# Building the fast path's row-to-edge mask from a centre and a half-width, with an fp16 intermediate

A Trainium2 kernel in raw Bass, reviewed for correctness before it was run.

## The reference

~~~python
import numpy as np
import jax
import jax.numpy as jnp
def _softmax(x, axis=-1):
    return jax.nn.softmax(x, axis=axis)
def _gelu(x):
    return jax.nn.gelu(x, approximate=True)
def _silu(x):
    return jax.nn.silu(x)
def _sigmoid(x):
    return jax.nn.sigmoid(x)
def _layernorm(x, axis=-1, eps=1e-05):
    m = jnp.mean(x, axis=axis, keepdims=True)
    v = jnp.var(x, axis=axis, keepdims=True)
    return (x - m) / jnp.sqrt(v + eps)
def _scatter_add(tgt, idx, src, axis=0):
    return tgt.at[idx].add(src)
def _segment_sum(src, seg, n):
    return jax.ops.segment_sum(src, seg, n)
kernel_name = 'mk_adj_preln_d2_adj_r2_505a44'
def setup_inputs(seed: int=0):
    np.random.seed(seed)
    _w = jnp.asarray
    def _rec_inputs():
        import jax
        import jax.numpy as jnp
        _gk = jax.random.key(seed)
        x = -0.0002928 + 1 * jax.random.normal(jax.random.fold_in(_gk, 1), (4096, 256), jnp.float32)
        _a = jax.random.bernoulli(jax.random.fold_in(_gk, 2), 0.000976562, (4096, 4096))
        _af = _a.astype(jnp.float32)
        adj = _af
        return (x, adj)
    x, adj = _rec_inputs()
    def _L0_gnn_setup():
        import jax, jax.numpy as jnp
        import numpy as np
        N = 4096
        D_IN = 256
        D_OUT = 256
        NEG_BIG = -9000000000000000.0
        key = jax.random.key(seed)
        kx, ka, kw, kb, kn, ke = jax.random.split(key, 6)
        x = jax.random.normal(kx, (N, D_IN), dtype=jnp.float32)
        adj = (jax.random.uniform(ka, (N, N)) > 0.9).astype(jnp.float32)
        stdv = 1.0 / np.sqrt(D_OUT)
        weight = jax.random.uniform(kw, (D_IN, D_OUT), minval=-stdv, maxval=stdv, dtype=jnp.float32)
        bias = jax.random.uniform(kb, (D_OUT,), minval=-stdv, maxval=stdv, dtype=jnp.float32)
        node_w = jax.random.uniform(kn, (D_IN, 1), minval=-1.0, maxval=1.0, dtype=jnp.float32)
        stdv_e = 1.0 / np.sqrt(D_IN)
        edge_w = jax.random.uniform(ke, (D_IN, D_IN), minval=-stdv_e, maxval=stdv_e, dtype=jnp.float32)
        return {'x': x, 'adj': adj, 'weight': weight, 'bias': bias, 'node_w': node_w, 'edge_w': edge_w}
    _L0_gnn_all = _L0_gnn_setup()
    _L0_gnn_in = {k: v for k, v in _L0_gnn_all.items() if k in ('weight', 'bias', 'node_w', 'edge_w')}
    del _L0_gnn_all
    def _L1_gnn_setup():
        import jax, jax.numpy as jnp
        import numpy as np
        KAPPA = -1.0
        EPS = 1e-10
        N, D_IN, D_OUT = (4096, 256, 256)
        def _artan_k(x):
            sc = np.sqrt(-KAPPA)
            return jnp.arctanh(jnp.clip(sc * x, -1.0 + 1e-07, 1.0 - 1e-07)) / sc
        def _tan_k(x):
            sc = np.sqrt(-KAPPA)
            return jnp.tanh(sc * x) / sc
        def _clamp_abs(x, eps=EPS):
            return jnp.where(x >= 0, 1.0, -1.0) * jnp.maximum(jnp.abs(x), eps)
        def _norm(x):
            return jnp.sqrt(jnp.maximum(jnp.sum(x * x, axis=-1, keepdims=True), EPS * EPS))
        def mobius_matvec(W, x):
            x_norm = _norm(x)
            mx = x @ W
            mx_norm = _norm(mx)
            res = _tan_k(mx_norm / x_norm * _artan_k(x_norm)) * (mx / mx_norm)
            return jnp.where(mx_norm <= EPS, 0.0, res)
        def mobius_scalar_mul(r, x):
            x_norm = _norm(x)
            return _tan_k(r * _artan_k(x_norm)) * (x / x_norm)
        def weighted_midpoint_lincomb(A, X):
            gamma = jnp.maximum(2.0 / (1.0 + KAPPA * jnp.sum(X * X, axis=-1, keepdims=True)), 1e-15)
            denom = _clamp_abs(A @ (gamma - 1.0))
            nom = A @ (gamma * X)
            two_mean = nom / denom
            sq = jnp.sum(two_mean * two_mean, axis=-1, keepdims=True)
            a_mean = two_mean / (1.0 + jnp.sqrt(jnp.maximum(1.0 + KAPPA * sq, EPS)))
            alpha = jnp.sum(A, axis=-1, keepdims=True)
            return mobius_scalar_mul(alpha, a_mean)
        def logmap0(x):
            xn = _norm(x)
            return _artan_k(xn) * x / xn
        def expmap0(u):
            un = _norm(u)
            return _tan_k(un) * u / un
        key = jax.random.key(seed)
        k1, k2, k3 = jax.random.split(key, 3)
        X = jax.random.normal(k1, (N, D_IN), dtype=jnp.float32) * 0.001
        A_hat = jax.random.uniform(k2, (N, N), dtype=jnp.float32) / N
        W = jax.random.normal(k3, (D_IN, D_OUT), dtype=jnp.float32) * 0.01
        return {'X': X, 'A_hat': A_hat, 'W': W}
    _L1_gnn_all = _L1_gnn_setup()
    _L1_gnn_in = {k: v for k, v in _L1_gnn_all.items() if k in ('W',)}
    del _L1_gnn_all
    return {'x': x, 'adj': adj, 'L0_gnn_weight': _L0_gnn_in['weight'], 'L0_gnn_bias': _L0_gnn_in['bias'], 'L0_gnn_node_w': _L0_gnn_in['node_w'], 'L0_gnn_edge_w': _L0_gnn_in['edge_w'], 'L1_gnn_W': _L1_gnn_in['W']}
def reference(x, adj, L0_gnn_weight, L0_gnn_bias, L0_gnn_node_w, L0_gnn_edge_w, L1_gnn_W):
    import jax
    import jax.numpy as jnp
    def _L0_gnn_ref(x, adj, weight, bias, node_w, edge_w):
        import jax, jax.numpy as jnp
        import numpy as np
        N = 4096
        D_IN = 256
        D_OUT = 256
        NEG_BIG = -9000000000000000.0
        node_att = jax.nn.softmax(x @ node_w, axis=0)
        h = x @ edge_w
        e = h @ h.T
        e = jnp.where(adj > 0, e, NEG_BIG)
        edge_att = jax.nn.softmax(e, axis=1)
        combined_att = node_att * edge_att
        support = x @ weight
        output = adj * combined_att @ support
        return output + bias
    def _L1_gnn_ref(X, A_hat, W):
        import jax, jax.numpy as jnp
        import numpy as np
        KAPPA = -1.0
        EPS = 1e-10
        N, D_IN, D_OUT = (4096, 256, 256)
        def _artan_k(x):
            sc = np.sqrt(-KAPPA)
            return jnp.arctanh(jnp.clip(sc * x, -1.0 + 1e-07, 1.0 - 1e-07)) / sc
        def _tan_k(x):
            sc = np.sqrt(-KAPPA)
            return jnp.tanh(sc * x) / sc
        def _clamp_abs(x, eps=EPS):
            return jnp.where(x >= 0, 1.0, -1.0) * jnp.maximum(jnp.abs(x), eps)
        def _norm(x):
            return jnp.sqrt(jnp.maximum(jnp.sum(x * x, axis=-1, keepdims=True), EPS * EPS))
        def mobius_matvec(W, x):
            x_norm = _norm(x)
            mx = x @ W
            mx_norm = _norm(mx)
            res = _tan_k(mx_norm / x_norm * _artan_k(x_norm)) * (mx / mx_norm)
            return jnp.where(mx_norm <= EPS, 0.0, res)
        def mobius_scalar_mul(r, x):
            x_norm = _norm(x)
            return _tan_k(r * _artan_k(x_norm)) * (x / x_norm)
        def weighted_midpoint_lincomb(A, X):
            gamma = jnp.maximum(2.0 / (1.0 + KAPPA * jnp.sum(X * X, axis=-1, keepdims=True)), 1e-15)
            denom = _clamp_abs(A @ (gamma - 1.0))
            nom = A @ (gamma * X)
            two_mean = nom / denom
            sq = jnp.sum(two_mean * two_mean, axis=-1, keepdims=True)
            a_mean = two_mean / (1.0 + jnp.sqrt(jnp.maximum(1.0 + KAPPA * sq, EPS)))
            alpha = jnp.sum(A, axis=-1, keepdims=True)
            return mobius_scalar_mul(alpha, a_mean)
        def logmap0(x):
            xn = _norm(x)
            return _artan_k(xn) * x / xn
        def expmap0(u):
            un = _norm(u)
            return _tan_k(un) * u / un
        XW = mobius_matvec(W, X)
        AXW = weighted_midpoint_lincomb(A_hat, XW)
        return expmap0(jax.nn.relu(logmap0(AXW)))
    h = jnp.maximum(_layernorm(x, axis=-1), 0.0)
    x = x + _L0_gnn_ref(h, adj, L0_gnn_weight, L0_gnn_bias, L0_gnn_node_w, L0_gnn_edge_w)
    h = jnp.maximum(_layernorm(x, axis=-1), 0.0)
    x = x + _L1_gnn_ref(h, adj, L1_gnn_W)
    return x
_drawn_inputs = setup_inputs
def setup_inputs(seed=0):
    import zlib
    import numpy as np
    out = dict(_drawn_inputs(seed))
    spreads = {}
    factors = {'L0_gnn_weight': 8.0, 'L0_gnn_node_w': 8.0, 'L0_gnn_edge_w': 8.0}
    for name, (base, spread) in spreads.items():
        noise = np.random.default_rng([zlib.crc32(name.encode()), seed]).standard_normal(out[name].shape)
        drawn = base * np.exp(spread * noise) if base else spread * noise
        out[name] = jnp.asarray(drawn.astype(out[name].dtype))
    for name, factor in factors.items():
        out[name] = (out[name] * factor).astype(out[name].dtype)
    return out
~~~

## The kernel before

This version passed the check below.

Parts that the change does not touch are left out, as marked.

~~~python
import math
from contextlib import ExitStack
import concourse.bass as bass
from concourse import mybir
P = 128
ALU = mybir.AluOpType
ACT = mybir.ActivationFunctionType
F32 = mybir.dt.float32
BF16 = mybir.dt.bfloat16
F16 = mybir.dt.float16
I32 = mybir.dt.int32
AX = mybir.AxisListType.X
RMAX = bass.bass_isa.ReduceOp.max
RADD = bass.bass_isa.ReduceOp.add
LN_EPS = 1e-5
EPS = 1e-10
CLIP = 1.0 - 1e-7
CLIP32 = 1.0 - 2.0 ** -23
ATCLIP = 0.5 * math.log((1.0 + CLIP32) / (1.0 - CLIP32))
NEG_BIG = -9000000000000000.0
GB = 4
SLOTS = 16
BPW = 3
TILES = 5
MAIN = 4
OCT = 8
SPILL = 2
def gnn_program(nc, x, adj, weight, bias, node_w, edge_w, W1, out):
    N, D = x.shape
    NB = N // P
    NG = NB // GB
    assert NG % 2 == 0 and NG >= 4
    KD = D // P
    DY = D + 1
    DYP = DY + 3
    CH = 512
    NCH = N // CH
    WORK = 30240
    P0_AT = 25600
    KEY = 256
    BITS = N // KEY
    UNITS = 2
    HALVES = 4
    UW = N // UNITS
    GT = GB * TILES
    EW = TILES * P
    EXP = 127 + 8
    MASK = -(1 << 23)
    TPC = CH // P
    table_h = nc.dram_tensor("table_h", [N, D], F32, kind="Internal").ap()
    table_y = nc.dram_tensor("table_y", [N, DYP], F32, kind="Internal").ap()
    rows = lambda t: t.rearrange("(b p) d -> p b d", p=P)
    x_r, out_r, th_r, ty_r = rows(x), rows(out), rows(table_h), rows(table_y)
    with ExitStack() as ctx:
        def sb(name, shape, dt=F32):
            return ctx.enter_context(nc.sbuf_tensor(name, shape, dt))
        def sem(name):
            return ctx.enter_context(nc.semaphore(name))
        bank = [ctx.enter_context(nc.psum_tensor(f"bank{i}", [P, CH], F32)) for i in range(8)]
# ... lines 60 to 65 left out
        GXW = 3 * D // 2
# ... lines 67 to 202 left out
        MEAN, VAR, STD, RSTD, NMR = (cs(k) for k in range(15, 20))
        BATCHES = ((0, 1, 2, 3), (4, 5, 6), (7,))
# ... lines 205 to 286 left out
        A = {n: sem("ga_" + n) for n in (
            "hn", "staged", "stage_free", "setT", "setTc", "adj", "x", "done", "gT", "gTc", "scores",
            "masked", "max", "exp", "weights", "pt", "ptc", "agg", "aggc", "aggT", "aggTc", "proj")}
        def ga_sp(e):
            e.dma_start(hn, th_r).then_inc(A["hn"], 16)
# ... lines 292 to 296 left out
        def ga_dve(d):
# ... lines 298 to 304 left out
            with d.Fori(0, NB) as i:
# ... lines 306 to 312 left out
                d.drain()
                d.tensor_reduce(sc[:, 0:1], em, AX, ALU.max)
                d.drain()
                d.tensor_scalar(sc[:, 1:2], sc[:, 0:1], -1.0, None, ALU.mult)
                d.drain().then_inc(A["max"], 1)
                d.wait_ge(A["exp"], i + 1)
                d.tensor_tensor(em, em, ad, ALU.mult)
# ... lines 320 to 370 left out
                for k in range(KD):
                    last = t.transpose(bank[6][:, k * P:(k + 1) * P], ag[:, k * P:(k + 1) * P], ident[:, :])
                last.then_inc(A["aggT"], 1)
                t.wait_ge(A["aggTc"], i + 1)
                for k in range(KD):
                    last = t.matmul(bank[7][:, 0:D], agT[:, k, :], w0[:, k, :], start=(k == 0), stop=(k == KD - 1))
                last.then_inc(A["proj"], 1)
        def ga_act(a):
            a.sem_inc(A["setTc"], 1)
            with a.Fori(0, NB) as t:
                a.wait_ge(A["setT"], t + 1)
                for c in range(KD):
                    a.activation(hnT[:, c, bass.ds(t * P, P)], bank[2][:, c * P:(c + 1) * P], ACT.Copy)
                a.drain().then_inc(A["setTc"], 1)
            with a.Fori(0, NB) as i:
                a.wait_ge(A["gT"], i + 1)
                a.activation(gT.rearrange("p a b -> p (a b)"), bank[2][:, 0:D], ACT.Copy).then_inc(A["gTc"], 1)
                a.wait_ge(A["max"], i + 1)
                a.activation(em, em, ACT.Exp, bias=sc[:, 1:2], accum_out=sc[:, 2:3]).then_inc(A["exp"], 1)
                for c in range(NCH):
                    a.wait_ge(A["pt"], NCH * i + c + 1)
                    a.activation(pt[:, c % 2, :], bank[3 + c % 2][:, :], ACT.Copy).then_inc(A["ptc"], 1)
                a.wait_ge(A["agg"], i + 1)
                a.activation(ag, bank[5][:, 0:D], ACT.Copy).then_inc(A["aggc"], 1)
                a.wait_ge(A["aggT"], i + 1)
                a.activation(agT.rearrange("p a b -> p (a b)"), bank[6][:, 0:D], ACT.Copy).then_inc(A["aggTc"], 1)
        SPILL_AT = 24400
        adu, o = arena(0, 2, UNITS, UW)
        abf, o = arena(o, HALVES, UW, dt=BF16)
        gat, o = arena(o, 2 * GT, D)
        gat = gat.rearrange("p (k n) d -> p k n d", k=2)
        wid, o = arena(o, BITS, P, dt=BF16)
        idb, o = arena(o, P, dt=BF16)
        iokb, o = arena(o, KEY, dt=BF16)
        upper, o = arena(o, P, dt=BF16)
        iow, o = arena(o, EW, dt=F16)
        iok, o = arena(o, KEY)
        posc, o = arena(o, TILES)
        t16, o = arena(o, 2, GB, SLOTS)
        ia, o = arena(o, GB, SLOTS)
        ib, o = arena(o, GB, SLOTS)
        wf, o = arena(o, GB, SLOTS)
        cf, o = arena(o, GB, SLOTS)
        tp, o = arena(o, GB, SLOTS)
        r1, o = arena(o, GB, SLOTS)
        e48, o = arena(o, GB, BPW * SLOTS)
        s16, o = arena(o, GB, SLOTS)
        nv, o = arena(o, 2, GB)
        nvb, o = arena(o, GB, dt=BF16)
        cnt, o = arena(o, 2, GB, UNITS)
        ends, o = arena(o, 2, GB)
        vt, o = arena(o, GB, 2 * SLOTS + 2, dt=F16)
        oh, o = arena(o, 2 * GT, SLOTS)
        oh = oh.rearrange("p (k n) s -> p k n s", k=2)
        rr, o = arena(o, GT)
        jj, o = arena(o, GT)
        ixf, o = arena(o, 2, GT)
        ee, o = arena(o, 2, GT)
        es, o = arena(o, GB, SLOTS)
        sm, o = arena(o, 6, GB)
        pr, o = arena(o, GB, SLOTS)
        e3, o = arena(o, GT, 4, dt=BF16)
        m3, o = arena(o, GB, 4, dt=BF16)
        pe_, o = arena(o, GT)
        ot, o = arena(o, GT, P, dt=BF16)
        otp, o = arena(o, GT, P)
        assert o <= WORK, o
        xr2 = front[:, 0, :].rearrange("p (k b d) -> p k b d", k=2, b=GB)
        flat = front[:, :, :].rearrange("p a n -> p (a n)")
        am = flat[:, 2 * GB * D:2 * GB * D + GB * EW].bitcast(BF16).rearrange("p (k b e) -> p k b e", k=2, b=GB)
        spare = flat[:, 2 * GB * D + GB * EW:]
        assert KEY == D
        key = fs[:, 0:2, :]
        aT = spare[:, 2 * KEY:2 * KEY + 2 * D].rearrange("p (k c n) -> p k c n", k=2, c=KD)
        low = spare[:, 2 * KEY + 2 * D:].bitcast(BF16)
        oe = low[:, 0:GT * 3 * SLOTS].rearrange("p (n q s) -> p n q s", q=3, s=SLOTS)
        zeros = low[:, GT * 3 * SLOTS:GT * 3 * SLOTS + GB * SLOTS]
        junk = fs[:, 0:4, :]
        flat_fs = fs[:, :, :].rearrange("p a n -> p (a n)")
        assert GB * EW == 2 * TILES * D and GT * SLOTS <= TILES * D
        am1 = flat_fs.bitcast(BF16).rearrange("p (b e) -> p b e", b=GB)
        jt = flat_fs[:, 0:GT * SLOTS].rearrange("p (n s) -> p n s", s=SLOTS)
        idx = sb("idx", [P, NB * TILES], I32)
        first_e = sb("first_e", [P, NB])
        last_e = sb("last_e", [P, NB])
        bad = sb("bad", [P, NB])
        badc = sb("badc", [P, 2])
        ddum = sb("ddum", [P, 1])
        tab = sb("tab", [P, 1])
        flag = sb("flag", [P, 1], I32)
        t6b = bank[6][:, :].bitcast(BF16)
        L = {n: sem("fa_" + n) for n in (
            "conv",
            "pack",
            "key",
            "nv",
            "start",
            "m",
            "v",
            "idx",
            "x",
            "xb",
            "ott",
            "otc",
            "exp_g",
            "dot",
            "ohe",
            "es",
            "smax",
            "m3",
            "pexp",
            "mx",
            "den",
            "less",
            "otp",
            "otp_act",
            "agg",
            "aggc",
            "proj",
            "x1",
            "flag1")}
        L["adj"] = [sem(f"fa_adj{n}") for n in range(2)]
        L["gat"] = [[sem(f"fa_gat{k}{b}") for b in range(GB)] for k in range(2)]
        def fast_constants(p):
            p.iota(iow, pattern=[[1, EW]], base=0, channel_multiplier=0, allow_small_or_imprecise_dtypes=True)
            p.iota(iok, pattern=[[1, KEY]], base=0, channel_multiplier=0, allow_small_or_imprecise_dtypes=True)
            p.drain()
            p.iota(posc, pattern=[[P, TILES]], base=0, channel_multiplier=1, allow_small_or_imprecise_dtypes=True)
            p.memset(wid, 0.0)
            p.tensor_copy(idb, ident[:, :])
            p.tensor_copy(iokb, iok)
            p.memset(upper, 1.0)
            p.memset(bad[:, :], 0.0)
            p.drain()
            for m in range(BITS):
                p.affine_select(out=wid[:, m, :], in_=wid[:, m, :], compare_op=ALU.not_equal, fill=float(KEY << m),
                                base=0, pattern=[[-1, P]], channel_multiplier=1)
            p.affine_select(out=upper, in_=upper, compare_op=ALU.is_gt, fill=0.0, base=0, pattern=[[1, P]],
                            channel_multiplier=-1)
            p.drain().then_inc(s_const, 1)
        def load_block(e, n, k):
            if isinstance(n, int) and n < 2:
                rows_n = adj[n * P:(n + 1) * P, :]
            else:
                e.wait_ge(L["conv"], UNITS * (n - 1))
                rows_n = adj[bass.ds(n * P, P), :]
            e.dma_start(adu[:, k, :, :].rearrange("p h n -> p (h n)"), rows_n).then_inc(L["adj"][k], 16)
        EARLY = GB + 2
        def fast_load(e):
            with e.Fori(0, (NB - EARLY) // 2) as j:
                for n in range(2):
                    load_block(e, 2 * j + EARLY + n, n)
        def unit_conv(a, g, k, u):
            b, h = u // UNITS, u % UNITS
            a.wait_ge(L["adj"][b % 2], 16 * (2 * g + b // 2 + 1))
            a.wait_ge(L["pack"], UNITS * GB * g + UNITS * b + h + 1)
            a.activation(abf[:, u % HALVES, :], adu[:, b % 2, h, :], ACT.Copy,
                         accum_out=cnt[:, k, b, h:h + 1]).then_inc(L["conv"], 1)
        def early_act(a):
            def beside(n):
                if 1 <= n <= UNITS * GB:
# ... lines 532 to 536 left out
        def fast_act(a):
            a.sem_inc(L["otc"], 1)
            def body(wd, ls, at_, ag_):
                def conv(u, group):
                    if group:
                        g, k = group
                        if u == 0 and not (isinstance(g, int) and g < 2):
                            a.wait_ge(L["nv"], g - 1)
                        unit_conv(a, g, k, u)
                ahead = (wd[0] + 1, 1 - wd[1]) if wd and not (isinstance(wd[0], int) and wd[0] + 1 >= NG) else None
# ... lines 547 to 643 left out
        BY_DVE = GT - 10
        EB = (3, 4, 5)
# ... lines 646 to 664 left out
        def fast_pe(t):
            t.sem_inc(L["agg"], 2 * GB)
            t.sem_inc(L["proj"], 2)
            def body(wd, ls, at_, ag_):
# ... lines 669 to 684 left out
                def ott(b):
                    if at_:
# ... lines 687 to 692 left out
                        for q in range(TILES):
                            last = t.transpose(t6b[:, q * P:(q + 1) * P], am[:, k, b, q * P:(q + 1) * P], idb)
                        last.then_inc(L["ott"], 1)
                def aggregate(b, c):
# ... lines 697 to 713 left out
                if ls:
                    t.wait_ge(L["nv"], ls[0] + 1)
                    t.matmul(bank[2][:, 0:GB], upper, nvb, start=True, stop=True).then_inc(L["start"], 1)
                if ag_ and not (isinstance(ag_[0], int) and ag_[0] == 0):
# ... lines 718 to 725 left out
                if ls:
                    g, k = ls
                    for b in range(GB):
                        t.wait_ge(L["m"], GB * g + b + 1)
                        for q in range(TILES):
                            last = t.matmul(bank[2 + b // 2][:, ((b % 2) * TILES + q) * 33:
                                                             ((b % 2) * TILES + q) * 33 + 33],
                                            am[:, k, b, q * P:(q + 1) * P], vt[:, b, 0:33], start=True, stop=True)
                        if b % 2:
                            last.then_inc(L["v"], 1)
# ... lines 736 to 744 left out
                def exp_g(first, last_):
                    if at_:
                        g, k = at_
                        for p in range(first, last_):
# ... lines 749 to 752 left out
                            for n in (2 * p, 2 * p + 1):
                                b, q = n // TILES, n % TILES
                                for c in range(3):
                                    last = t.matmul(bank[EB[p % 3]][:, n % 2 * D:(n % 2 + 1) * D],
                                                    am[:, k, b, q * P:(q + 1) * P],
                                                    gx_b[:, at(g * GB + b), c * D:(c + 1) * D],
                                                    start=(c == 0), stop=(c == 2))
# ... lines 760 to 786 left out
                if at_:
                    t.wait_ge(L["m3"], g + 1)
                    for n in range(GT):
                        last = t.matmul(bank[3][:, n * 4:n * 4 + 3], am[:, k, n // TILES, n % TILES * P:
                                                                        (n % TILES + 1) * P],
                                        m3[:, n // TILES, 0:3], start=True, stop=True)
# ... lines 793 to 796 left out
        def keys(d, g, k, pair, banks):
# ... lines 798 to 800 left out
            for b in bs:
                d.max(t16[:, k, b, 0:8], bank[banks[b % 2]][:, 0:KEY])
            d.drain()
            for b in bs:
# ... lines 805 to 807 left out
            for b in bs:
                d.max(t16[:, k, b, 8:16], key[:, b % 2, :])
            d.drain()
        es_sums = bank[2][:, 0:GB * SLOTS].rearrange("p (b s) -> p b s", s=SLOTS)
        def early_dve(d):
            d.sem_inc(L["key"], 2)
            def beside(n):
                if n == 6:
                    keys(d, 0, 0, 0, (6, 7))
                if n == NG + 1:
                    keys(d, 0, 0, 1, (6, 7))
                if n == NG + 2:
                    d.drain()
                    d.tensor_reduce(cs(0)[:, 0:1], logit[:, :], AX, ALU.max)
                    d.drain().then_inc(s_red, 1)
                    edge_list(d, 0, 0, None)
            return beside
        def edge_list(d, g, k, at_):
                ti, tw = ia.bitcast(I32), ib.bitcast(I32)
                if at_:
                    d.wait_ge(L["es"], at_[0] + 1)
                    d.scalar_tensor_tensor(es, pr, -1e30, es_sums, ALU.mult, ALU.add)
                then(d, d.tensor_copy(ti, t16[:, k, :, :]))
                if at_:
                    d.tensor_reduce(sm[:, 0, :], es, AX, ALU.max)
                then(d, d.tensor_scalar(ti, ti, KEY - 1, None, ALU.bitwise_and))
                if at_:
                    d.tensor_scalar(sm[:, 1, :], sm[:, 0, :], -1.0, None, ALU.mult)
                    d.tensor_copy(m3[:, :, 0], sm[:, 0, :])
                d.tensor_copy(cf, ti)
                if at_:
                    d.drain().then_inc(L["smax"], 1)
                    d.tensor_tensor(sm[:, 4, :], sm[:, 0, :], m3[:, :, 0], ALU.subtract)
                else:
                    d.drain()
                then(d, d.tensor_tensor(wf, t16[:, k, :, :], cf, ALU.subtract))
                if at_:
                    d.tensor_copy(m3[:, :, 1], sm[:, 4, :])
                then(d, d.tensor_scalar(tp.bitcast(I32), wf.bitcast(I32), MASK, None, ALU.bitwise_and))
                if at_:
                    d.tensor_tensor(m3[:, :, 2], sm[:, 4, :], m3[:, :, 1], ALU.subtract)
                    d.drain().then_inc(L["m3"], 1)
                for v in range(BPW):
                    if v + 1 < BPW:
                        d.tensor_tensor(r1, (wf, r1)[v > 0], tp, ALU.subtract)
                    then(d, d.tensor_tensor(e48[:, :, v * SLOTS:(v + 1) * SLOTS], tp, cf, ALU.add))
                    if v + 1 < BPW:
                        then(d, d.tensor_scalar(tp.bitcast(I32), r1.bitcast(I32), MASK, None, ALU.bitwise_and))
                for b in range(GB):
                    d.max(s16[:, b, 0:8], e48[:, b, :])
                d.drain()
                for b in range(GB):
                    d.match_replace(e48[:, b, :], s16[:, b, 0:8], e48[:, b, :], -1.0)
                d.drain()
                for b in range(GB):
                    d.max(s16[:, b, 8:16], e48[:, b, :])
                d.drain()
                d.tensor_scalar(wf, s16, float(KEY), None, ALU.is_ge)
                d.tensor_scalar(tw, s16.bitcast(I32), 23, None, ALU.logical_shift_right)
                d.tensor_reduce(alpha[:, grp(g)], cnt[:, k, :, :], AX, ALU.add)
                then(d, d.tensor_copy(ti, s16))
                d.tensor_reduce(nv[:, k, :], wf, AX, ALU.add)
                then(d, d.tensor_scalar(ti, ti, KEY - 1, None, ALU.bitwise_and))
                d.tensor_copy(nvb, nv[:, k, :])
                d.drain().then_inc(L["nv"], 1)
                d.tensor_tensor(sm[:, 5, :], alpha[:, grp(g)], nv[:, k, :], ALU.not_equal)
                d.tensor_scalar(vt[:, :, 0:SLOTS], tw, EXP, None, ALU.subtract)
                d.tensor_copy(vt[:, :, SLOTS:2 * SLOTS], ti)
                d.drain()
        def fast_dve(d):
            d.memset(zeros, 0.0)
            d.drain()
            d.sem_inc(L["otp"], 1)
            d.sem_inc(L["x1"], 2 * GB)
            bc = lambda v, shape, axis: v.unsqueeze(axis).broadcast_to(shape)
            def edges(g, k):
                d.wait_ge(L["start"], g + 1)
                then(d, d.tensor_copy(ends[:, 0, :], bank[2][:, 0:GB]))
                d.tensor_copy(vt[:, :, 2 * SLOTS:2 * SLOTS + 1].rearrange("p b o -> p (b o)"), ends[:, 0, :])
                d.tensor_copy(first_e[:, grp(g)], ends[:, 0, :])
                then(d, d.tensor_tensor(ends[:, 1, :], ends[:, 0, :], nv[:, k, :], ALU.add))
                d.tensor_copy(last_e[:, grp(g)], ends[:, 1, :])
                d.scalar_tensor_tensor(bad[:, grp(g)], ends[:, 1, :], float(EW), sm[:, 5, :], ALU.is_gt, ALU.max)
                for b in range(GB):
                    d.tensor_scalar(am1[:, b, :], iow, ends[:, 1, b:b + 1], None, ALU.is_lt)
                d.drain()
                for b in range(GB):
                    d.scalar_tensor_tensor(am[:, k, b, :], iow, ends[:, 0, b:b + 1], am1[:, b, :],
                                           ALU.is_ge, ALU.mult).then_inc(L["m"], 1)
                for v in range(2):
                    half = slice(v * GT // 2, (v + 1) * GT // 2)
                    sel = bank[2 + v][:, 0:33 * GT // 2].rearrange("p (n s) -> p n s", s=33)
                    d.wait_ge(L["v"], 2 * g + v + 1)
                    d.tensor_tensor(rr[:, half].rearrange("p (b q) -> p b q", q=TILES), bc(posc, [P, 2, TILES], 1),
                                    sel[:, :, 32].rearrange("p (b q) -> p b q", q=TILES), ALU.subtract)
                    d.tensor_copy(jt[:, half, :], sel[:, :, SLOTS:2 * SLOTS])
                d.drain()
                for v in range(2):
                    half = slice(v * GT // 2, (v + 1) * GT // 2)
                    sel = bank[2 + v][:, 0:33 * GT // 2].rearrange("p (n s) -> p n s", s=33)
                    d.scalar_tensor_tensor(jt[:, half, :], sel[:, :, 0:SLOTS], float(KEY), jt[:, half, :], ALU.mult,
                                           ALU.add)
                then(d, d.tensor_tensor(oh[:, k, :, :], bc(iok[:, 0:SLOTS], [P, GT, SLOTS], 1),
                                        bc(rr, [P, GT, SLOTS], 2), ALU.is_equal))
                then(d, d.tensor_tensor(jt, jt, oh[:, k, :, :], ALU.mult))
                then(d, d.tensor_reduce(jj, jt, AX, ALU.add))
                d.tensor_scalar(ix[:, k, :], jj, 0.0, float(N - 1), ALU.max, ALU.min)
                d.drain().then_inc(L["idx"], 1)
                d.tensor_copy(idx[:, bass.ds(g * GT, GT) if not isinstance(g, int) else slice(g * GT, g * GT + GT)],
                              ix[:, k, :])
            def dots(g, k, first, last):
                for p in range(first, last):
                    for n in (2 * p, 2 * p + 1):
                        if n % TILES == 0:
                            d.wait_ge(L["gat"][k][n // TILES], 8 * TILES * (g - k) + 16 * TILES)
                        if n % 2 == 0 and p >= 2:
                            d.wait_ge(L["dot"], GT // 2 * g + p - 1)
                        d.wait_ge(L["exp_g"], GT // 2 * g + p + 1)
                        dot = d.tensor_tensor_reduce(out=junk[:, n % 4, :], in0=gat[:, k, n, :],
                                                     in1=bank[EB[p % 3]][:, n % 2 * D:(n % 2 + 1) * D],
                                                     scale=1.0, scalar=0.0, op0=ALU.mult, op1=ALU.add,
                                                     accum_out=ee[:, 0, n:n + 1])
                        if n % 2:
                            dot.then_inc(L["dot"], 1)
            def by_slot(g, k):
                d.drain()
                e, r = ee[:, 0, :], ee[:, 1, :]
                then(d, d.tensor_copy(e3[:, :, 0], e))
                d.tensor_tensor(pr, bc(iok[:, 0:SLOTS], [P, GB, SLOTS], 1),
                                bc(nv[:, k, :], [P, GB, SLOTS], 2), ALU.is_ge)
                then(d, d.tensor_tensor(r, e, e3[:, :, 0], ALU.subtract))
                then(d, d.tensor_copy(e3[:, :, 1], r))
                then(d, d.tensor_tensor(e3[:, :, 2], r, e3[:, :, 1], ALU.subtract))
                d.tensor_tensor(oe, bc(oh[:, k, :, :], [P, GT, 3, SLOTS], 2),
                                bc(e3[:, :, 0:3], [P, GT, 3, SLOTS], 3), ALU.mult)
                d.drain().then_inc(L["ohe"], 1)
            def row_max(g, k):
                d.wait_ge(L["es"], g + 1)
                then(d, d.scalar_tensor_tensor(es, pr, -1e30, es_sums, ALU.mult, ALU.add))
                then(d, d.tensor_reduce(sm[:, 0, :], es, AX, ALU.max))
                d.tensor_scalar(sm[:, 1, :], sm[:, 0, :], -1.0, None, ALU.mult)
                then(d, d.tensor_copy(m3[:, :, 0], sm[:, 0, :]))
                d.drain().then_inc(L["smax"], 1)
                then(d, d.tensor_tensor(sm[:, 4, :], sm[:, 0, :], m3[:, :, 0], ALU.subtract))
                then(d, d.tensor_copy(m3[:, :, 1], sm[:, 4, :]))
                d.tensor_tensor(m3[:, :, 2], sm[:, 4, :], m3[:, :, 1], ALU.subtract)
                d.drain().then_inc(L["m3"], 1)
            def weights(g, k):
                d.wait_ge(L["den"], g + 1)
                d.reciprocal(sm[:, 4, :], sm[:, 2, :])
                d.wait_ge(L["mx"], g + 1)
                then(d, d.tensor_reduce(ee[:, 1, :], bank[3][:, 0:4 * GT].rearrange("p (n s) -> p n s", s=4)[:, :, 0:3],
                                        AX, ALU.add))
                d.tensor_tensor(ee[:, 1, :], ee[:, 0, :], ee[:, 1, :], ALU.subtract)
                d.tensor_tensor(sm[:, 3, :], sm[:, 4, :], natt[:, grp(g)], ALU.mult)
                d.drain().then_inc(L["less"], 1)
                d.wait_ge(L["agg"], GB * g + 2 * GB)
                d.wait_ge(L["pexp"], g + 1)
                d.tensor_tensor(otp[:, 0:BY_DVE, :], ot[:, 0:BY_DVE, :],
                                bc(pe_[:, 0:BY_DVE], [P, BY_DVE, P], 2), ALU.mult)
                d.drain().then_inc(L["otp"], 1)
            def new_x(g, k, b):
                d.wait_ge(L["xb"], g + 1)
                d.wait_ge(L["proj"], GB * g + b // 2 * 2 + 4)
                d.scalar_tensor_tensor(x1[:, at(g * GB + b), :],
                                       bank[7 - b // 2][:, b % 2 * D:(b % 2 + 1) * D], sm[:, 3, b:b + 1],
                                       xr2[:, k, b, :], ALU.mult, ALU.add).then_inc(L["x1"], 1)
            def body(wd, ls, at_, ag_):
                if ls and not at_:
# ... lines 977 to 1061 left out
        def root(d, i_):
            d.tensor_scalar(i_, i_, EPS * EPS, None, ALU.max)
            ask(d)
        def artanh_first(d, i_, y, u, t):
# ... lines 1066 to 1070 left out
        def artanh_second(d, o_, y, u, t):
            then(d, d.tensor_scalar(u, u, 1.0, None, ALU.subtract))
            then(d, d.tensor_scalar(t, u, 0.0, None, ALU.is_equal))
            d.tensor_tensor(u, u, t, ALU.add)
            then(d, d.tensor_tensor(o_, o_, t, ALU.add))
# ... lines 1076 to 1079 left out
        def lengths_dve(d, part):
            if part == 0:
                d.tensor_scalar(S1, S1, EPS * EPS, None, ALU.max)
                pose(d)
            if part == 1:
# ... lines 1085 to 1097 left out
        EARLY_M, LATE_M = slice(0, 20), slice(20, NB)
        def mobius_dve(d, c, phase):
            MN, ATH, Z, TH, R, Q, GAM, GR, GM1, T1, T2 = (col[:, k, c] for k in range(3, 14))
            if phase == 0:
                d.tensor_scalar(S2[:, c], S2[:, c], EPS * EPS, None, ALU.max)
                pose(d)
            if phase == 1:
# ... lines 1105 to 1110 left out
            if phase == 2:
# ... lines 1112 to 1116 left out
                then(d, d.reciprocal(T1, Q))
                then(d, d.tensor_scalar(GAM, T1, 2.0, 1e-15, ALU.mult, ALU.max))
                d.tensor_tensor(GR, GAM, R, ALU.mult)
                then(d, d.tensor_scalar(GM1, GAM, 1.0, None, ALU.subtract))
        def mobius_act(a, c, phase):
            if phase == 0:
# ... lines 1123 to 1130 left out
        M = {n: sem("gm_" + n) for n in ("y", "adj", "adj_used", "t", "tc", "nom", "nomc", "alpha")}
# ... lines 1132 to 1177 left out
        def squares(d, n):
            v = nom[:, at(n), 0:D]
            d.scalar_tensor_tensor(fs[:, 0, :], v, 0.0, v, ALU.max, ALU.mult, accum_out=SP[:, at(n)])
            d.scalar_tensor_tensor(fs[:, 1, :], v, 0.0, v, ALU.min, ALU.mult, accum_out=SN[:, at(n)])
        assert nom_end <= WORK
        MW, SW = MAIN * P, SPILL * P
        CW = MW + SW
# ... lines 1185 to 1189 left out
        otf = otf.rearrange("p (k q) n -> p k q n", k=2)
        iow2, o = arena(o, MW, dt=F16)
        idb2, o = arena(o, P, dt=BF16)
        mm2, o = arena(o, 2, CW, dt=BF16)
# ... lines 1194 to 1209 left out
        F = {n: sem("fm_" + n) for n in (
# ... lines 1211 to 1223 left out
        X = {n: sem("sx_" + n) for n in ("counts", "total", "places", "move_dve", "move_pool", "found", "idx")}
        def spill_counts(d):
            d.tensor_tensor(nva, last_e[:, :], first_e[:, :], ALU.subtract)
            d.drain().then_inc(X["counts"], 1)
        def spill_totals(p):
# ... lines 1229 to 1231 left out
        def spill_places(d):
            by_oct = lambda v: v.rearrange("p (o b) -> p o b", b=OCT)
            d.wait_ge(X["total"], 1)
            d.memset(shift, 0.0)
            then(d, d.tensor_scalar(over, total, float(MW), 0.0, ALU.subtract, ALU.max))
            for b in range(1, OCT):
                then(d, d.tensor_tensor(by_oct(shift)[:, :, b], by_oct(shift)[:, :, b - 1],
                                        by_oct(over)[:, :, b - 1], ALU.add))
            d.tensor_tensor(place, shift, over, ALU.add)
            d.tensor_scalar(spill_first, first_e[:, :], float(MW), float(MW), ALU.max, ALU.subtract)
            d.tensor_scalar(spill_last, last_e[:, :], float(MW), float(MW), ALU.max, ALU.subtract)
            d.drain()
            then(d, d.scalar_tensor_tensor(bad[:, :], place, float(SW), bad[:, :], ALU.is_gt, ALU.max))
            d.tensor_tensor(spill_first, spill_first, shift, ALU.add)
            d.tensor_tensor(spill_last, spill_last, shift, ALU.add)
            d.tensor_reduce(badc[:, 0:1], bad[:, :], AX, ALU.max)
            d.tensor_scalar(place, shift, posc[:, 0:1], 1.0, ALU.add, ALU.add)
            d.tensor_scalar(over, over, posc[:, 0:1], None, ALU.is_gt)
            d.drain().then_inc(L["flag1"], 1)
            then(d, d.tensor_tensor(place, place, over, ALU.mult))
            d.tensor_scalar(place, place, 1.0, None, ALU.subtract)
            fifth = idx[:, :].rearrange("p (n q) -> p n q", q=TILES)[:, :, TILES - 1]
            d.tensor_scalar(part[:, 0, :].bitcast(I32), fifth, 8, None, ALU.logical_shift_right)
# ... lines 1255 to 1258 left out
        def spill_moves(v, blocks):
            for n in blocks:
                v.tensor_scalar(move[:, n, :], iow[:, 0:SW], place[:, n:n + 1], None, ALU.is_equal)
        def spill_pe(t):
            t.wait_ge(X["move_dve"], 1)
# ... lines 1264 to 1302 left out
        FIRST, THEN, LAST = slice(0, 20), slice(20, 28), slice(28, NB)
        AT_FIRST, AT_THEN, AT_OUT = 21, 29, 25
        def fm_dve(d):
            d.sem_inc(F["m"], 2)
            d.wait_ge(F["const"], 1)
            def mask(n):
                d.wait_ge(F["t"], n + 1)
                d.tensor_scalar(mm1[:, 0:MW], iow2, last_e[:, n:n + 1], None, ALU.is_lt)
                then(d, d.tensor_scalar(mm1[:, MW:CW], iow2[:, 0:SW], spill_last[:, n:n + 1], None, ALU.is_lt))
                d.scalar_tensor_tensor(mm2[:, n % 2, 0:MW], iow2, first_e[:, n:n + 1], mm1[:, 0:MW], ALU.is_ge, ALU.mult)
                d.scalar_tensor_tensor(mm2[:, n % 2, MW:CW], iow2[:, 0:SW], spill_first[:, n:n + 1], mm1[:, MW:CW],
                                       ALU.is_ge, ALU.mult)
                d.drain().then_inc(F["m"], 1)
            def measured(n):
# ... lines 1317 to 1415 left out
        ALL = slice(0, NB)
        def midpoint_dve(d, c, phase):
# ... lines 1418 to 1421 left out
            if phase == 0:
                d.drain()
                then(d, d.tensor_scalar(U1, den, 0.0, None, ALU.is_ge))
                d.tensor_tensor(S0, SP, SN, ALU.add)
                then(d, d.tensor_scalar(U1, U1, 2.0, -1.0, ALU.mult, ALU.add))
                then(d, d.tensor_tensor(DN, den, U1, ALU.mult))
                then(d, d.scalar_tensor_tensor(DN, DN, EPS, U1, ALU.max, ALU.mult))
                then(d, d.reciprocal(RD, DN))
                then(d, d.tensor_tensor(S4, S0, RD, ALU.mult))
                then(d, d.tensor_tensor(S4, S4, RD, ALU.mult))
                then(d, d.tensor_scalar(S14, S4, -1.0, 1.0, ALU.mult, ALU.add))
                d.tensor_scalar(S14, S14, EPS, None, ALU.max)
                pose(d)
            if phase == 1:
# ... lines 1436 to 1438 left out
                then(d, d.tensor_tensor(NN, R4, WW, ALU.mult))
                then(d, d.tensor_scalar(NN, NN, EPS, None, ALU.max))
                artanh_first(d, NN, U1, U2, U3)
                pose(d)
            if phase == 2:
# ... lines 1444 to 1447 left out
                d.tensor_tensor(U1, U1, WW, ALU.mult)
                then(d, d.tensor_scalar(TA, TA, ATCLIP, -ATCLIP, ALU.min, ALU.max))
                then(d, d.tensor_tensor(U1, U1, RD, ALU.mult))
                then(d, d.tensor_tensor(FF, TA, U1, ALU.mult))
                d.tensor_tensor(U1, FF, RP, ALU.mult)
                then(d, d.tensor_tensor(U2, FF, RN, ALU.mult))
                then(d, d.scalar_tensor_tensor(S5, U2, -1.0, U1, ALU.mult, ALU.max))
                then(d, d.tensor_scalar(NN, S5, EPS, None, ALU.max))
                d.reciprocal(U1, NN)
                pose(d)
# ... lines 1458 to 1469 left out
        SCALED_BY = {"dve": (0, 2, 4, 5, 7), "pool": (1, 3), "act": (6,)}
# ... lines 1471 to 1652 left out
        def _(p):
# ... lines 1654 to 1660 left out
            def split(g, k):
# ... lines 1662 to 1665 left out
                for b in (2, 3, 0, 1):
# ... lines 1667 to 1669 left out
                    p.tensor_tensor(gx_b[:, blk, 2 * D:3 * D], res[:, k, b, :], gx_b[:, blk, D:2 * D],
                                    ALU.subtract)
                p.drain().then_inc(s_restfree, 1)
            p.sem_inc(s_restfree, 2)
# ... lines 1674 to 1755 left out
        def _(d):
            d.sem_inc(f0.hT, 1)
            d.sem_inc(f0.prod_used, 1)
            def first(st, nm, tr, pd):
                def rest(b):
                    if pd:
# ... lines 1762 to 1765 left out
                        d.tensor_tensor(res[:, k, b, :], bank[2 + b][:, 0:D], gx_b[:, at(g * GB + b), 0:D],
                                        ALU.subtract).then_inc(s_rest, 1)
                        d.tensor_copy(logit[:, at(g * GB + b)], bank[2 + b][:, D:DY])
                if tr:
# ... lines 1770 to 1795 left out
_INS = ['x', 'adj', 'L0_gnn_weight', 'L0_gnn_bias', 'L0_gnn_node_w', 'L0_gnn_edge_w', 'L1_gnn_W']
def kernel(**inputs):
# ... lines 1798 to 1802 left out
    for name in _INS:
        a = np.ascontiguousarray(inputs[name])
        arrays[f"in_{name}"] = a
        args.append(nc.dram_tensor(f"in_{name}", a.shape, mybir.dt.from_np(a.dtype), kind="ExternalInput").ap())
    out = nc.dram_tensor("out_0", inputs['x'].shape, F32, kind="ExternalOutput").ap()
# ... lines 1808 to 1810 left out
~~~

## The change

The fast path needs a 0/1 mask `am` that marks, for each row, the edge positions from the row's start to its end. The change replaces two bound comparisons by a distance test: each row gets a centre and a half-width `(nv - 1) / 2`, and a position belongs to the row when its distance stays within the half-width. Both passes become single-source `tensor_scalar` operations on 16-bit data, so the second pass is no longer a two-tensor operation. The intermediate `am1` becomes fp16 so that half-integers are held exactly.

~~~diff
--- before.py
+++ after.py
@@ -447,9 +447,9 @@
         zeros = low[:, GT * 3 * SLOTS:GT * 3 * SLOTS + GB * SLOTS]
         junk = fs[:, 0:4, :]
         flat_fs = fs[:, :, :].rearrange("p a n -> p (a n)")
         assert GB * EW == 2 * TILES * D and GT * SLOTS <= TILES * D
-        am1 = flat_fs.bitcast(BF16).rearrange("p (b e) -> p b e", b=GB)
+        am1 = flat_fs.bitcast(F16).rearrange("p (b e) -> p b e", b=GB)
         jt = flat_fs[:, 0:GT * SLOTS].rearrange("p (n s) -> p n s", s=SLOTS)
         idx = sb("idx", [P, NB * TILES], I32)
         first_e = sb("first_e", [P, NB])
         last_e = sb("last_e", [P, NB])
@@ -887,14 +887,18 @@
                 d.tensor_copy(first_e[:, grp(g)], ends[:, 0, :])
                 then(d, d.tensor_tensor(ends[:, 1, :], ends[:, 0, :], nv[:, k, :], ALU.add))
                 d.tensor_copy(last_e[:, grp(g)], ends[:, 1, :])
                 d.scalar_tensor_tensor(bad[:, grp(g)], ends[:, 1, :], float(EW), sm[:, 5, :], ALU.is_gt, ALU.max)
+                d.tensor_scalar(ends[:, 1, :], nv[:, k, :], 0.5, -0.5, ALU.mult, ALU.add)
+                d.drain()
+                then(d, d.tensor_tensor(ends[:, 0, :], ends[:, 0, :], ends[:, 1, :], ALU.add))
                 for b in range(GB):
-                    d.tensor_scalar(am1[:, b, :], iow, ends[:, 1, b:b + 1], None, ALU.is_lt)
+                    d.tensor_scalar(am1[:, b, :], iow, ends[:, 0, b:b + 1], ends[:, 1, b:b + 1],
+                                    ALU.subtract, ALU.max)
                 d.drain()
                 for b in range(GB):
-                    d.scalar_tensor_tensor(am[:, k, b, :], iow, ends[:, 0, b:b + 1], am1[:, b, :],
-                                           ALU.is_ge, ALU.mult).then_inc(L["m"], 1)
+                    d.tensor_scalar(am[:, k, b, :], am1[:, b, :], ends[:, 1, b:b + 1], None,
+                                    ALU.is_equal).then_inc(L["m"], 1)
                 for v in range(2):
                     half = slice(v * GT // 2, (v + 1) * GT // 2)
                     sel = bank[2 + v][:, 0:33 * GT // 2].rearrange("p (n s) -> p n s", s=33)
                     d.wait_ge(L["v"], 2 * g + v + 1)
~~~

## The check

The check is the build for the chip, then a run in the instruction-level simulator with its race detector on. The run must end, and the outputs must be finite and agree with the reference within bounds. The ways it can end:

A. it passes
B. a data race: two accesses to the same memory (SBUF, PSUM or DRAM) that nothing orders, a PSUM bank conflict among them
C. a semaphore race: a wait that different increments can meet, or an increment or clear that is not ordered with a wait and can change what the wait sees
D. deadlock or hang: instructions wait on each other for ever, whether the build finds the cycle, the simulator stops, or the run times out
E. NaN or inf turns up in an output or on the way
F. wrong values: finite, but they differ from the reference by more than the check allows
G. a read of memory that was never written or still holds another tile's data, or an access out of bounds
H. the build refuses the kernel: no space, an operand or instruction that the hardware rules do not allow, or a check of the builder such as low-precision accumulation
I. the chip stops the program with an error

## The review, before the run

**Order on `ends`.** `first_e` and column 32 of `vt` read `ends[:, 0, :]` before a drained instruction, so the later overwrite of the start is safe. `last_e` and `bad` read `ends[:, 1, :]`, and the new `d.tensor_scalar(ends[:, 1, :], nv[:, k, :], 0.5, -0.5, ...)` overwrites it with no drain between. This is a write after reads on one in-order engine. The hazard the Trainium skill's VectorE page measures is read after write. Every new read of a fresh value has a drain in front of it. A strict detector could object, but this is a small risk.

**Semaphores.** `L["m"]` still rises once per `b`, four per group, on the instruction that writes `am`. The PE wait `GB * g + b + 1` is unchanged. `jt` shares bytes with `am1[:, 0, :]`, but its first write follows `wait_ge(L["v"], ...)`. PE raises that only after `m` for b = 0 and 1, so the reuse is ordered as before.

**Shapes and dtypes.** The bitcast to `F16` keeps the byte layout of `am1`. Both pointer scalars are fp32. `is_equal` with a pointer scalar on fp16 `iow` already appears in `spill_moves`. Half-integers below 640 are exact in fp16, so the equality test loses nothing to rounding.

**The mask itself, the place that deserves the least trust.** With start s and count n, h = (n-1)/2 and c = s + h. The first pass computes `ALU.subtract, ALU.max`, that is max(e - c, h), and the second tests equality with h. That holds for every e - c <= h, including all e < s. Take s = 100, n = 4: h = 1.5, c = 101.5. At e = 10 the value is max(-91.5, 1.5) = 1.5, so the mask is 1 where it must be 0. Only the upper bound is tested; nothing takes the magnitude of e - c. The old `ALU.is_ge` supplied the lower bound, and no other line now does. An empty row has h = -0.5 and gets ones for every e < s, where the old mask was all zero.

**What follows from it.** An edge of row r now sums over rows r to 127.
- Column 32 gives a sum of starts, so `rr` goes far negative and `oh` is zero except for the last row's edges. `jj` becomes 0, and the clamp keeps the gather in bounds.
- `es_sums` is therefore zero for almost every row, and the row maximum of a non-empty row is 0.
- An empty row has maximum -1e30 through `pr`. At about four edges per row some 1.8% of rows are empty, about two per block. Their mask now adds -1e30 to `mx` for all earlier edges.
- `weights` forms `ee[:, 0, :]` minus that sum, about +1e30, and hands it on with `less` to produce `pe_`. No clamp is visible, and an exponential of it is infinite.
- Without empty rows the result is similar. With the weights scaled by 8, one score is several hundred or more, and `exp_g` sums up to 128 rows of `gx_b` against a subtracted maximum near one row's score. The exponential overflows fp32.
- `otp` multiplies `ot` by `pe_`, and 0 times inf is NaN. That reaches the aggregation and `x1`, which is also the residual of the output.

**Fallback.** `bad` uses the true ends and the count comparison, both computed before the overwrite. A block holds about 512 edges against EW = 640, so nothing visible selects the general path. `first_e` and `last_e` stay correct, so the second layer's masks are sound, but its input is already spoiled.

The remaining doubt is whether an unseen line bounds the exponent, which would leave finite wrong values.

Chances: A 3%, B 5%, C 1%, D 1%, E 66%, F 21%, G 1%, H 1%, I 1%.

Forecast: E

## The result

The version failed with a data race.

~~~text
RaceCondition: Single-core race (core 0)
WRITE(work) without proper synchronization with prior op READ(work) which is DVE instruction #220, but this WRITE is only synchronized with DVE instructions through #218.
Prior Instruction I-7408 : DVE TensorScalarPtr out=[dt.float32@bad_set:[[32, 128], [1, 4]]] in=[dt.float32@work_set+25187:[[30240, 128], [1, 4]], 640, dt.float32@work_set+26103:[[30240, 128], [1, 4]]] op0=AluOpType.is_gt reverse0=False op1=AluOpType.max reverse1=False apply_transpose=False is_tensor_scalar_addr=False is_scalar_tensor_tensor=True is_tensor_tensor_scan=False negate_second_output=False 
Current Instruction I-7409 : DVE TensorScalarPtr out=[dt.float32@work_set+25187:[[30240, 128], [1, 4]]] in=[dt.float32@work_set+25157:[[30240, 128], [1, 4]], 0.5, -0.5] op0=AluOpType.mult reverse0=False op1=AluOpType.add reverse1=False apply_transpose=False is_tensor_scalar_addr=False is_scalar_tensor_tensor=False is_tensor_tensor_scan=False negate_second_output=False 
Prior Instruction Traceback:
  File
~~~

## The repair

A later version passed the same check. Against the failing version:

~~~diff
--- before.py
+++ after.py
@@ -882,28 +882,26 @@
             bc = lambda v, shape, axis: v.unsqueeze(axis).broadcast_to(shape)
             def edges(g, k):
                 d.wait_ge(L["start"], g + 1)
                 then(d, d.tensor_copy(ends[:, 0, :], bank[2][:, 0:GB]))
                 d.tensor_copy(vt[:, :, 2 * SLOTS:2 * SLOTS + 1].rearrange("p b o -> p (b o)"), ends[:, 0, :])
                 d.tensor_copy(first_e[:, grp(g)], ends[:, 0, :])
                 then(d, d.tensor_tensor(ends[:, 1, :], ends[:, 0, :], nv[:, k, :], ALU.add))
                 d.tensor_copy(last_e[:, grp(g)], ends[:, 1, :])
                 d.scalar_tensor_tensor(bad[:, grp(g)], ends[:, 1, :], float(EW), sm[:, 5, :], ALU.is_gt, ALU.max)
-                d.tensor_scalar(ends[:, 1, :], nv[:, k, :], 0.5, -0.5, ALU.mult, ALU.add)
                 d.drain()
-                then(d, d.tensor_tensor(ends[:, 0, :], ends[:, 0, :], ends[:, 1, :], ALU.add))
+                then(d, d.tensor_scalar(ends[:, :, :], ends[:, :, :], 0.5, None, ALU.subtract))
                 for b in range(GB):
                     d.tensor_scalar(am1[:, b, :], iow, ends[:, 0, b:b + 1], ends[:, 1, b:b + 1],
-                                    ALU.subtract, ALU.max)
+                                    ALU.max, ALU.min)
                 d.drain()
                 for b in range(GB):
-                    d.tensor_scalar(am[:, k, b, :], am1[:, b, :], ends[:, 1, b:b + 1], None,
-                                    ALU.is_equal).then_inc(L["m"], 1)
+                    d.tensor_tensor(am[:, k, b, :], am1[:, b, :], iow, ALU.is_equal).then_inc(L["m"], 1)
                 for v in range(2):
                     half = slice(v * GT // 2, (v + 1) * GT // 2)
                     sel = bank[2 + v][:, 0:33 * GT // 2].rearrange("p (n s) -> p n s", s=33)
                     d.wait_ge(L["v"], 2 * g + v + 1)
                     d.tensor_tensor(rr[:, half].rearrange("p (b q) -> p b q", q=TILES), bc(posc, [P, 2, TILES], 1),
                                     sel[:, :, 32].rearrange("p (b q) -> p b q", q=TILES), ALU.subtract)
                     d.tensor_copy(jt[:, half, :], sel[:, :, SLOTS:2 * SLOTS])
                 d.drain()
                 for v in range(2):
~~~

## Why

The fault is an overwrite with no drain in front of it. These three lines follow each other on the Vector engine:

`d.tensor_copy(last_e[:, grp(g)], ends[:, 1, :])`
`d.scalar_tensor_tensor(bad[:, grp(g)], ends[:, 1, :], float(EW), sm[:, 5, :], ALU.is_gt, ALU.max)`
`d.tensor_scalar(ends[:, 1, :], nv[:, k, :], 0.5, -0.5, ALU.mult, ALU.add)`

The first two read `ends[:, 1, :]`. The third, which the change added, writes it. The new `d.drain()` stands after that write, where it orders the write with later reads. It does not order the earlier reads with the write.

The message matches this exactly. The prior instruction I-7408 writes `bad_set` and reads `work_set+25187`, with 640 (`EW`) as its scalar and `is_gt` then `max` as its operations. The current instruction I-7409 reads `work_set+25157`, applies 0.5 and -0.5, and writes `work_set+25187`. The two numbers are adjacent.

The arena order agrees, if the left-out helper packs without padding. Take `nv` to begin at 25157. Its 8 words, 2 for `nvb` and 16 for `cnt` put `ends` at 25183. Row 1 of `ends` is then at 25187, and `nv[:, k, :]` is the k = 0 row.

The message says the write is synchronized only through Vector instruction #218, while the reader is #220. The last ordering point before the write is the `then` around the add that forms `ends[:, 1, :]`. The body of `then` is left out, but its use fits an instruction followed by a drain. Counting forward, the `last_e` copy would be #219. It reads the same words and is just as unordered, though the tool names only #220.

The repair removes the overwrite from `nv`. It keeps the `d.drain()`, which now follows the `bad` line directly. Only then does `then(d, d.tensor_scalar(ends[:, :, :], ends[:, :, :], 0.5, None, ALU.subtract))` overwrite `ends`. All earlier readers of both rows now lie before a drain, so this is a real ordering and does not merely hide the pair from the detector. The smallest cure for the race alone would be one `d.drain()` before the failing line (not run).

The other changed lines have nothing to do with the race. They replace the mask arithmetic, which was wrong in its own right. The failing version tests `max(e - c, h) == h`, with h half the row's edge count less one half and c the start plus h. That holds for every e up to the row's last edge, including all e below its start. With start 100 and 4 edges, position 10 gives max(-91.5, 1.5) = 1.5 and is marked.

The repair clamps e between start - 0.5 and end - 0.5, then compares the result with e through `iow`. Equality holds only from the start to the end minus one. An empty row clamps to a half-integer and matches nothing.

So a version with only the drain added should still give a wrong mask. Whether that would show as NaN or as finite wrong values is not settled, because the run ended with the race and shows no values. The passing version changes both things at once, so no run separates them.

## On a chip

Nothing shown settles it. The Trainium skill's VectorE page measures stale data for a read after a write with no semaphore between two Vector instructions, and says an instruction that is not held may start before the earlier one has drained; it reports no measurement of a write by one instruction after a read by an earlier one. If the write did overtake the reads, `last_e` and the `bad` test could use the half-width in place of the row's end.

## The review in hindsight

The review found the exact lines. It wrote that `last_e` and `bad` read `ends[:, 1, :]` and that the new write "overwrites it with no drain between". It then dismissed the pair: "This is a write after reads on one in-order engine", and "A strict detector could object, but this is a small risk." It gave B only 5%.

The step that went wrong was treating in-order issue as the order the check demands. That a page measures only read after write does not show that write after read is safe. The check runs with a race detector, so an unordered pair is enough to fail, whatever the chip would do. The placement of the new `d.drain()`, after the write and not before it, was visible in the diff.

The mask analysis was sound: `subtract` then `max` loses the lower bound, and the repair replaces those lines. The chain from there to an overflow in an exponential depends on lines that are left out and was not run. Even granting it, the racing write comes earlier in `edges` than the first write of `am1`, so a run that stops at the first fault it meets reports the race first, as this one did. The review named the cause but chose another letter.

## What to carry to other kernels

When a change reuses a scratch operand for a second value, list every earlier reader of it and look for what orders each one before the new write. For a reader on the same engine, look for a drain or a wait on its completion between the two; for a reader on another engine, look for a wait from which the reader's completion follows, such as one on a semaphore that the reader, or a drain after it on its engine, raises. A drain after the write orders it with later accesses, not with the earlier reads. When two faults are present on one engine, place them in program order: here the check reported the earlier one, and a race can end the run before a wrong value is seen.
